# A change to a kernel

A Trainium2 kernel in raw Bass. Each change is traced through the code before it is run; then its result is given, and at the end why.

## The inputs

From the reference program:

~~~python
kernel_name = 'mk_flamingo_gated_d2_seqx_r4_f0cb65'
~~~

The reference program's inputs, by name, type and shape:

~~~text
x: float32 [16, 100, 256]
ctx_1024: float32 [16, 361, 256]
mask_Bx1xSxS2_bk1: bool [16, 1, 100, 361]
g_xattn: float32 [2]
g_ffn: float32 [2]
L0_xattn_Wq: float32 [256, 256]
L0_xattn_bq: float32 [256]
L0_xattn_Wk: float32 [256, 256]
L0_xattn_bk: float32 [256]
L0_xattn_Wv: float32 [256, 256]
L0_xattn_bv: float32 [256]
L0_xattn_Wo: float32 [256, 256]
L0_xattn_bo: float32 [256]
L0_ffn_W_gate_router: float32 [256, 8]
L0_ffn_expert_bias: float32 [8]
L0_ffn_Wg: float32 [8, 256, 192]
L0_ffn_Wu: float32 [8, 256, 192]
L0_ffn_Wd: float32 [8, 192, 256]
L0_ffn_Wg_s: float32 [256, 192]
L0_ffn_Wu_s: float32 [256, 192]
L0_ffn_Wd_s: float32 [192, 256]
L1_xattn_W_q: float32 [256, 256]
L1_xattn_W_k: float32 [256, 256]
L1_xattn_W_v: float32 [256, 256]
L1_xattn_W_o: float32 [256, 256]
L1_xattn_b_o: float32 [256]
L1_ffn_gate_W: float32 [8, 256]
L1_ffn_gate_b: float32 [8]
L1_ffn_wi_W: float32 [1024, 256]
L1_ffn_wi_b: float32 [1024]
L1_ffn_wo_W: float32 [256, 1024]
L1_ffn_wo_b: float32 [256]
L1_ffn_lora_A: float32 [8, 4, 256]
L1_ffn_lora_B: float32 [8, 1024, 4]
~~~

## The kernel

This version passes the check below. Parts that the changes do not touch are left out, as marked.

~~~python
import concourse.bass as bass
from concourse import mybir
from contextlib import ExitStack
F32 = mybir.dt.float32
F32R = mybir.dt.float32r
BF16 = mybir.dt.bfloat16
U8 = mybir.dt.uint8
U32 = mybir.dt.uint32
ALU = mybir.AluOpType
ACT = mybir.ActivationFunctionType
AX = mybir.AxisListType
B, S, S2, D, H = 16, 100, 361, 256, 16
HD = D // H
P = 128
KT = D // P
HH = H // KT
GB = 4
NG = B // GB
GT = GB * S
NKT = -(-S2 // P)
KROWS = [min(P, S2 - t * P) for t in range(NKT)]
# ... lines 22 to 30 stand in the diff
E1, R1, F1 = 8, 4, 1024
NFT1 = F1 // P
EPS = 1e-5
ROUTE_EPS = 1e-20
MASKED = -1e15
SCALE = float(HD) ** -0.5
KPART = [0, 1, 2, 0, 1, 0]
QPART = [0, 0, 0, 1, 1, 2]
NST = len(KPART)
KRUNS = [(0, 3), (3, 2), (5, 1)]
SROWS = NST * HD
MROWS = 2
KSROWS = SROWS + MROWS
def build(nc, io, out):
    ctx = ExitStack()
    with ctx:
        def sb(name, shape, dt=F32):
            return ctx.enter_context(nc.sbuf_tensor(name, shape, dt))
        def sem(name):
            return ctx.enter_context(nc.semaphore(name))
        def dram(name, shape, dt):
            return nc.dram_tensor(name, shape, dt, kind="Internal").ap()
        ps = ctx.enter_context(nc.psum_tensor("ps", [P, 8, 512], F32))
        x_sb = sb("x_sb", [S, B, D])
        ident = sb("ident", [P, P])
        iota8 = sb("iota8", [S, E])
        w_attn = [{n: sb(f"w{n}{l}", [P, KT, D]) for n in "qkvo"} for l in range(2)]
        bq4 = [sb(f"bq4_{l}", [P, KT]) for l in range(2)]
# ... lines 59 to 62 left out
        stat = sb("stat", [S, B, 6])
        mean_var = sb("mean_var", [S, B, 2])
        var_eps = sb("var_eps", [S, B])
        rstd = sb("rstd", [S, B])
        neg_half = sb("neg_half", [S, B])
        xn = sb("xn", [S, GB, D])
        xT = sb("xT", [P, KT, B * S])
        scr_q = dram("scr_q", [NST, KT, P, B * S], BF16)
        scr_k = dram("scr_k", [2, NST, KT, P, S2], BF16)
        scr_ones = dram("scr_ones", [MROWS, H * S2 + NKT * P - S2], BF16)
        scr_pad = dram("scr_pad", [SROWS, NKT * P - S2], BF16)
# ... lines 74 to 78 left out
        s_x = [sem(f"x_loaded{g}") for g in range(NG)]
        s_wa = [{n: sem(f"attn{l}_w{n}") for n in "kqvo"} for l in range(2)]
        s_wq = [sem(f"wq_scaled{l}") for l in range(2)]
# ... lines 82 to 89 stand in the diff
              "mhi", "msplit", "mT", "mp", "sT", "exp", "pv", "o_copied", "oT", "rec", "on", "onv", "onT", "onT_copied", "wo",
              "addb", "x")
        sa = [{n: sem(f"a{l}_{n}") for n in AN if l == 0 or n not in ("bias", "biasT", "onv")} for l in range(2)]
# ... lines 93 to 96 left out
        s0 = {n: sem(f"f0_{n}") for n in ("lgT", "lg_copied", "lg", "sc", "rt", "wT", "wT_copied", "w_stored", "w_bc",
                                          "g", "u", "silu", "gu", "h", "y", "y_copied", "yT", "x",
                                          "whi", "wlo", "xh", "xl", "hi", "lo")}
        s1 = {n: sem(f"f1_{n}") for n in ("lgT", "lg_copied", "lg", "rt", "rT", "rT_copied", "h_ready", "h", "y",
                                          "y_copied", "yT", "x", "whi", "wlo", "xh", "xl", "hi", "lo", "rTl")}
        s_ones = sem("ones_kept")
        s_rows = sem("stack_rows_restored")
        s_vones = sem("value_ones_restored")
        s_out = sem("out_stored")
        GA = E1 * R1 + E1
        T = {}
        def overlay(place, *groups):
            base, end = nc.sbuf_base, nc.sbuf_base
            for group in groups:
                with ExitStack() as scope:
                    for name, shape, dt in group:
                        T[name] = scope.enter_context(nc.sbuf_tensor(name, shape, dt))
# ... lines 114 to 145 left out
        kp, kr, lgT, yT, prob, wbc, xh, xl = (T[n] for n in ("kp", "kr", "lgT", "yT", "prob", "wbc", "xh", "xl"))
        qr, qp, gu, hh, hlo, hhi, KS, QS, masku, maskTu, biasq, biasT = (
# ... lines 148 to 151 left out
        Wg, Wu, Wd, Wgh, Wuh, Wdh, Wgl, Wul, Wdl = (T[f"W{n}{part}"] for part in ("", "h", "l") for n in "gud")
# ... lines 153 to 162 left out
        Wr = asb("Wr", [P, KT, E])
# ... lines 164 to 175 left out
        WgA = asb("WgA", [P, KT, GA])
# ... lines 177 to 187 left out
            return sum(1 + (t * P // F != (t * P + P - 1) // F) for t in range(i - 1))
# ... lines 189 to 195 stand in the diff
        block = ctx.enter_context(nc.Block())
        @block.sync
        def _(sp):
# ... lines 199 to 204 left out
            def mask_load(n, p, fresh):
                if not fresh:
                    sp.wait_ge(sa[0]["biasT"], START + n - 1)
                    sp.sem_inc(s_held, 1)
                sp.dma_start(masku[p][:, :], io["mask"][n]).then_inc(s_mask[p], 16)
# ... lines 210 to 221 stand in the diff
                a, d = sa[l], sd
                if half == 0:
                    sp.wait_ge(d["kst"][p], 16 * len(KRUNS) * (idx + 1))
# ... lines 225 to 231 left out
            def q_load(l, n, p, half):
                hs = slice(half * HH, (half + 1) * HH)
                sp.dma_start(QS[p][0:SROWS, hs, :],
                             scr_q[:, :, :, bass.ds(n * S, S)].rearrange("j k (d h) n -> (j k d) h n", h=H)[:, hs]).then_inc(sd["kload"][half][p], 16)
# ... lines 236 to 244 stand in the diff
                for g in range(NG):
                    sp.dma_start(x_sb[:, g * GB:(g + 1) * GB, :],
                                 io["x"][g * GB:(g + 1) * GB].rearrange("b s d -> s b d")).then_inc(s_x[g], 16)
            def small_vectors():
# ... lines 249 to 252 left out
                sp.dma_start(gates[:, 2:4], io["g_ffn"].partition_broadcast(P)).then_inc(s_const, 16)
                sp.dma_start(iota8[:, :], io["iota8"].partition_broadcast(S)).then_inc(s_const, 16)
                sp.dma_start(ebias[:, :], io["L0_ffn_expert_bias"].partition_broadcast(S)).then_inc(s_const, 16)
# ... lines 256 to 262 stand in the diff
                        sp.dma_start(w[:, k, F:FTOT].rearrange("p (e f) -> p e f", e=E),
                                     io[ro][:, k * P:(k + 1) * P].rearrange("e p f -> p e f")).then_inc(s_wf[0], 16)
# ... lines 265 to 283 left out
            def attn(l):
# ... lines 285 to 290 left out
                if l == 0:
                    for n in range(2):
                        mask_load(n, n, True)
# ... lines 294 to 301 stand in the diff
                    for p in range(2):
                        sp.dma_start(KS[p][SROWS:KSROWS, :], scr_ones).then_inc(s_rows, 16)
                        sp.dma_start(KS[p][0:SROWS, H * S2:], scr_pad).then_inc(s_rows, 16)
# ... lines 305 to 312 stand in the diff
                    q_load(l, 0, 0, half)
                q_store(l, 1)
# ... lines 315 to 346 left out
        def _(pool):
            nc.gpsimd.memset(neg_half[:, :], -0.5).then_inc(s_setup, 1)
# ... lines 349 to 361 stand in the diff
                pool.sem_inc(s_held, 1)
# ... lines 363 to 372 left out
            def k3(l, n):
                a = sa[l]
                pool.wait_ge(a["k2"], START + n + 1)
                nc.gpsimd.tensor_tensor(kp[:, 2, :, :], kr[:, :, :], kp[:, 1, :, :], ALU.subtract).then_inc(a["k3"], 1)
            def attn(l):
                def split_q(g):
                    u = g % 2
                    q = sq[u]
                    pool.wait_ge(q["q2"], START + l * JQ + g // 2 + 1)
                    nc.gpsimd.tensor_tensor(qp[u][:, 2, :, :], qr[u][:, :, :], qp[u][:, 1, :, :], ALU.subtract).then_inc(q["q3"], 1)
                if l == 0:
# ... lines 384 to 398 stand in the diff
                    bias(0, 0, 0, True)
# ... lines 400 to 406 left out
                with pool.Fori(0, B // 2 - 1) as i:
                    for u in range(2):
                        n = 2 * i + u + 2
                        k3(l, n)
# ... lines 411 to 420 stand in the diff
                    pool.wait_ge(s0["y"], START + NFT0 * g + i - 1)
# ... lines 422 to 427 left out
                    else:
                        half = F * (e + 1) - (i - 2) * P
                        nc.gpsimd.tensor_tensor(hh[i % 2][0:half, :], gu[i % 2][0:half, :], wbc[0:half, e, :],
                                                ALU.mult).then_inc(s0["h"], 1)
# ... lines 432 to 440 stand in the diff
            act.dma_start(w0[0][:, :, :], io["L0_xattn_Wk"].rearrange("(k p) n -> p k n", p=P)).then_inc(s_wa[0]["k"], 16)
            act.dma_start(bk[0][:, :], io["L0_xattn_bk"]).then_inc(s_bias, 16)
            act.dma_start(bq4[0][:, :], io["L0_xattn_bq"]).then_inc(s_bias, 16)
            act.dma_start(ident[:, :], io["ident"]).then_inc(s_ident, 16)
            act.dma_start(w0[1][:, :, :], io["L0_xattn_Wq"].rearrange("(k p) n -> p k n", p=P)).then_inc(s_wa[0]["q"], 16)
            act.dma_start(w0[2][:, :, :], io["L0_xattn_Wv"].rearrange("(k p) n -> p k n", p=P)).then_inc(s_wa[0]["v"], 16)
# ... lines 447 to 465 stand in the diff
                act.wait_ge(q["stored"], START + 16 * NST * (l * JQ + j))
# ... lines 467 to 470 left out
            def q_second(l, g):
                u, j = g % 2, g // 2
# ... lines 473 to 482 stand in the diff
                    act.wait_ge(d["kst"][stored[0]], 16 * len(KRUNS) * stored[1])
# ... lines 484 to 489 left out
            def v_copy(l, n, p, part):
                a = sa[l]
                act.wait_ge(a["v_ready"], START + 2 * n + part + 1)
                if part == 0:
                    nc.scalar.activation(V1[p][:, 0:2, :, 0:HD],
                                         ps[:, 4, :].rearrange("p (t h e) -> p t h e", t=2, h=H), ACT.Copy).then_inc(a["v_copied"], 1)
                else:
                    nc.scalar.activation(V1[p][0:KROWS[2], 2, :, 0:HD],
                                         ps[0:KROWS[2], 5, 0:D].rearrange("p (h e) -> p h e", h=H), ACT.Copy).then_inc(a["v_copied"], 1)
# ... lines 499 to 523 left out
            def step(l, b, u, i, has_o, has_k, has_2, has_b):
# ... lines 525 to 530 left out
                exps(l, b, 1, range(NKT))
# ... lines 532 to 538 stand in the diff
                if has_k:
# ... lines 540 to 543 left out
            def attn(l):
                if l == 1:
# ... lines 546 to 565 stand in the diff
                    act.wait_ge(s_const, NCONST)
# ... lines 567 to 576 left out
                with act.Fori(1, B // 2 - 2) as i:
                    for u in range(2):
# ... lines 579 to 585 stand in the diff
                act.wait_ge(s[ups], START + count * g)
# ... lines 587 to 601 stand in the diff
                rows = tile_rows0(i)
                act.wait_ge(s0["y"], START + NFT0 * g + max(i - 1, 0))
# ... lines 604 to 608 left out
            def group0(g, first, last):
                for i in range(NFT0):
                    rows = tile_rows0(i)
                    act.wait_ge(s0["g"], START + NFT0 * g + i + 1)
                    act.wait_ge(s0["gu"], START + NFT0 * g + max(i - 1, 0))
# ... lines 614 to 619 stand in the diff
                                             ACT.Copy).then_inc(s0["wT_copied"], 1)
                hidden_high(NFT0 - 1, g)
                if not last:
                    tokens_high(s0, g + 1, "u", NFT0)
                act.wait_ge(s0["y"], START + NFT0 * (g + 1))
                nc.scalar.activation(yT[:, :, :], ps[:, 4:4 + KT, 0:GT], ACT.Copy).then_inc(s0["y_copied"], 1)
# ... lines 626 to 631 stand in the diff
            act.dma_start(BT[:, :], io["loraBT"]).then_inc(s_wf[1], 16)
            attn(1)
            act.wait_ge(sa[1]["x"], START + B)
# ... lines 635 to 644 stand in the diff
            def group1(g, last):
                for i in range(NFT1):
# ... lines 647 to 657 left out
            with act.Fori(0, NG - 1) as g:
                group1(g, False)
# ... lines 660 to 666 stand in the diff
            def stats(p, b, done, count):
                dve.wait_ge(done, START + count)
                dve.sem_inc(s_held, 1)
                nc.vector.bn_stats(stat[:, b, :], x_sb[:, b, :]).then_inc(sn["stat"], 1)
            def stats_end(p, b0, b1):
# ... lines 672 to 686 stand in the diff
                dve.wait_ge(q["q3"], START + l * JQ + j)
                for m in range(KT):
                    dve.wait_ge(q["q1"], START + KT * (l * JQ + j) + m + 1)
                    nc.vector.scalar_tensor_tensor(qr[u][:, m, :], ps[:, QBANK[g] + m, 0:GT], bq4[l][:, m:m + 1], qp[u][:, 0, m, :],
                                                   ALU.add, ALU.subtract).then_inc(q["rest1"], 1)
# ... lines 692 to 741 left out
            def k_rest(l, n, m):
                a = sa[l]
                if m == 0:
                    dve.wait_ge(a["k3"], START + n)
                dve.wait_ge(a["k1"], START + KT * n + m + 1)
                nc.vector.scalar_tensor_tensor(kr[:, m, :], ps[:, 4 + m, 0:S2], bk[l][:, m:m + 1], kp[:, 0, m, :],
                                               ALU.add, ALU.subtract).then_inc(a["k_rest1"], 1)
            def maxima(l, n, p, h0, h1, banks):
                a = sa[l]
                if h0 == 0:
                    if l == 0:
                        dve.wait_ge(a["bias"], START + n + 1)
                        dve.sem_inc(s_held, 1)
                    dve.wait_ge(a["mT"], START + n)
                    dve.sem_inc(s_held, 1)
                for h in range(h0, h1):
                    if l == 0:
                        dve.wait_ge(a["s_ready"], START + H * n + h + 1)
                        dve.sem_inc(s_held, 1)
                        nc.vector.tensor_tensor_reduce(ps[0:S, banks[h % len(banks)], 0:S2], ps[0:S, banks[h % len(banks)], 0:S2], biasq[p][:, :], 1.0,
                                                       -3.0e38, ALU.add, ALU.max, mx[:, h:h + 1]).then_inc(a["max"], 1)
                    else:
                        dve.wait_ge(a["s_ready"], START + H * n + h + 1)
                        nc.vector.reduce_max(mx[:, h:h + 1], ps[0:S, banks[h % len(banks)], 0:S2], axis=AX.X).then_inc(a["max"], 1)
# ... lines 766 to 797 left out
            def step(l, b, u, i, has_o, has_k, has_2, has_b):
# ... lines 799 to 813 left out
# ... lines 814 to 831 stand in the diff
# ... lines 832 to 834 left out
                with dve.Fori(1, B // 2 - 2) as i:
# ... lines 836 to 853 stand in the diff
# ... lines 854 to 858 left out
            def hidden_low(s, i, count, rows):
                dve.wait_ge(s["hi"], START + count + i + 1)
                nc.vector.tensor_tensor(hlo[i % 2][0:rows, :], hh[i % 2][0:rows, :], hhi[i % 2][0:rows, :].bitcast(F32),
# ... lines 862 to 868 stand in the diff
# ... lines 869 to 885 left out
            def group0(g, last):
                for i in range(NFT0):
                    rows = tile_rows0(i)
                    dve.wait_ge(s0["silu"], START + NFT0 * g + i + 1)
                    dve.wait_ge(s0["u"], START + NFT0 * g + i + 1)
                    if i < 2:
                        dve.wait_ge(s0["y"], START + NFT0 * g)
                        dst = hh[i % 2]
                    else:
                        dve.wait_ge(s0["h"], START + scaled(NFT0 - 1) * g + scaled(max(i - 2, 1)))
                        dst = gu[i % 2]
                    nc.vector.tensor_tensor(dst[0:rows, :], ps[0:rows, 2 + i % 2, 0:GT], sg[i % 2][0:rows, :],
# ... lines 898 to 903 stand in the diff
                residual(s0, 0, g)
            with dve.Fori(0, NG - 1) as g:
                group0(g, False)
            stats_end(Q1, 0, B - GB)
            group0(NG - 1, True)
            stats_end(Q1, B - GB, B)
# ... lines 910 to 916 stand in the diff
# ... lines 917 to 929 left out
            group1(NG - 1, True)
# ... lines 931 to 964 stand in the diff
# ... lines 965 to 975 left out
            def project_v(l, n, p, t, k, last_k):
                a = sa[l]
                if t != 1 and k == 0:
                    pe.wait_ge(a["k_rest1"], START + KT * last_k + t // 2 + 1)
                dst = ps[0:KROWS[t], 4 + t // 2, (t % 2) * D:(t % 2 + 1) * D]
                x = mm(dst, cT[p][:, k, t * P:t * P + KROWS[t]], w_attn[l]["v"][:, k, :],
                       start=k == 0, stop=k == KT - 1)
                if t > 0 and k == KT - 1:
                    x.then_inc(a["v_ready"], 1)
# ... lines 985 to 1041 left out
            def step(l, b, u, i, has_o, has_k, has_2, has_b):
# ... lines 1043 to 1064 left out
                weigh(l, b, u, 0)
# ... lines 1066 to 1071 stand in the diff
                        if has_b:
                            project_v(l, b + 1, 1 - u, t, k, b + 2 if has_2 else B - 1)
                        if k == t % 2:
                            next_score(9 + t)
                next_score(12)
# ... lines 1077 to 1087 stand in the diff
                weigh(l, b, u, 3)
                if has_k:
                    project_k(l, b + 3, 1 - u, i + 1 + u, 1)
            def attn(l):
# ... lines 1092 to 1131 stand in the diff
                step(l, 0, 0, l * IB, False, True, True, True)
# ... lines 1133 to 1137 left out
                    step(l, b, b % 2, b // 2 + l * IB, True, b + 3 < B, b + 2 < B, b + 1 < B)
# ... lines 1139 to 1144 stand in the diff
                for t in range(GB):
                    for k in range(KT):
                        x = nc.tensor.transpose(ps[0:S, 6 + t // 2, (t % 2) * D + k * P:(t % 2) * D + (k + 1) * P],
                                                yT[:, k, t * S:(t + 1) * S], ident[:, :])
# ... lines 1149 to 1161 stand in the diff
            x.then_inc(s0["lg"], 1)
# ... lines 1163 to 1186 left out
            def down0(i, g):
# ... lines 1188 to 1191 left out
                for m in range(KT):
                    cols = slice(m * P, (m + 1) * P)
# ... lines 1194 to 1202 stand in the diff
                    if i > 1:
# ... lines 1204 to 1219 stand in the diff
                if b % HH == HH - 1:
# ... lines 1221 to 1271 left out
def kernel(**inputs):
# ... lines 1273 to 1298 left out
    arrays, io = {}, {}
# ... lines 1300 to 1302 left out
        io[n] = nc.dram_tensor(f"in_{n}", v.shape, mybir.dt.from_np(v.dtype), kind="ExternalInput").ap()
# ... lines 1304 to 1307 left out
~~~

## The check

Each version is built for the chip and then run in the instruction-level simulator with its race detector on. The run must end, and the outputs must be finite and agree with the reference within bounds. A version can fail by a data race, a semaphore race, a deadlock, NaN or inf, wrong values, a read of memory that it has not written, or a refusal by the build. The simulator fills memory that was never written with NaN and refuses most reads of bytes that still belong to an earlier tile.

## Change 1, to the kernel above

~~~diff
--- before.py
+++ after.py
@@ -22,9 +22,8 @@
 HQ = 4
 NHG = H // HQ
 SBANKS = (2, 3)
-SBANKS0 = (2, 3, 6, 7)
-QBANK = (0, 2, 0, 0)
-Q3_AT = (5, 10)
+SBANKS0 = (2, 3, 0, 1)
+QBANK = (0, 2, 0, 6)
 E, F = 8, 192
 FTOT = F + E * F
 NFT0 = -(-F // P) + E * F // P
@@ -82,8 +81,12 @@
         s_wf = [sem(f"ffn_weights{l}") for l in range(2)]
         s_setup = sem("setup_vec")
         s_gates = sem("gates_ready")
+        s_wr = sem("router_loaded")
         Q0, F0, Q1, F1N = range(4)
-        sn = {n: sem(f"norm_{n}") for n in ("stat", "mv", "veps", "rstd", "xn", "xnT", "xT0", "xT1")}
+        NBANKS = ((6, 2), (2,), (6,), (2,))
+        GE = NG - 1
+        NORM_AT = (4, 7, 10)
+        sn = {n: sem(f"norm_{n}") for n in ("stat", "mv", "veps", "rstd", "xn", "xnT", "xT")}
         sq = [{n: sem(f"q_{n}{u}") for n in ("ready", "q1", "rest1", "q2", "q3", "stored")} for u in range(2)]
         JQ = NG // 2
         AN = ("k_ready", "k1", "k_rest1", "k2", "k3", "v_ready", "v_copied", "bias", "biasT", "s_ready", "max",
@@ -189,7 +192,7 @@
         def tile_col0(i):
             return i * P if i < 2 else F + (i - 2) * P
         NCONST = 16 * 9
-        NSETUP = 8
+        NSETUP = 7
         s_held = sem("held_waits")
         START = 1
         COUNTED = [v for d in (sn, *sq, sa[0], s0, sa[1], s1) for v in d.values()]
@@ -210,12 +213,17 @@
                 sp.dma_start(maskTu[p][:, :, :], io["maskT"][n]).then_inc(s_mask[p], 16)
             def k_store(l, n, p, idx):
                 a, d = sa[l], sd
-                sp.wait_ge(a["k3"], START + n + 1)
                 if idx > 0 if isinstance(idx, int) else True:
                     for half in range(2):
                         sp.wait_ge(d["kload"][half][p], 32 * idx)
-                sp.sem_inc(s_held, 1)
-                for j, parts in KRUNS:
+                for j, parts in reversed(KRUNS):
+                    if parts == 1:
+                        sp.wait_ge(a["k1"], START + KT * (n + 1))
+                    elif parts == 2:
+                        sp.wait_ge(a["k2"], START + n + 1)
+                    else:
+                        sp.wait_ge(a["k3"], START + n + 1)
+                    sp.sem_inc(s_held, 1)
                     sp.dma_start(scr_k[p, j:j + parts].rearrange("j k p n -> p (j k) n"),
                                  kp[:, 0:parts, :, :].rearrange("p j k n -> p (j k) n")).then_inc(d["kst"][p], 16)
             def k_load(l, n, p, idx, half, fresh):
@@ -236,9 +244,13 @@
             def q_store(l, g):
                 u = g % 2
                 q = sq[u]
-                sp.wait_ge(q["q3"], START + l * JQ + g // 2 + 1)
-                sp.sem_inc(s_held, 1)
                 for r in range(NST):
+                    if QPART[r] == 0:
+                        sp.wait_ge(q["q1"], START + KT * (l * JQ + g // 2 + 1))
+                    elif QPART[r] == 1:
+                        sp.wait_ge(q["q2"], START + l * JQ + g // 2 + 1)
+                    else:
+                        sp.wait_ge(q["q3"], START + l * JQ + g // 2 + 1)
                     sp.dma_start(scr_q[r, :, :, g * GT:(g + 1) * GT].rearrange("k p n -> p k n"),
                                  qp[u][:, QPART[r], :, :]).then_inc(q["stored"], 16)
             def x_load():
@@ -256,7 +268,7 @@
                 sp.dma_start(gb_b[:, :], io["L1_ffn_gate_b"].partition_broadcast(S)).then_inc(s_const, 16)
                 sp.dma_start(wob[:, :], io["L1_ffn_wo_b"]).then_inc(s_const, 16)
             def later_weights():
-                sp.dma_start(Wr[:, :, :], io["L0_ffn_W_gate_router"].rearrange("(k p) e -> p k e", p=P)).then_inc(s_wf[0], 16)
+                sp.dma_start(Wr[:, :, :], io["L0_ffn_W_gate_router"].rearrange("(k p) e -> p k e", p=P)).then_inc(s_wr, 16)
                 for w, sh, ro in ((Wg, "L0_ffn_Wg_s", "L0_ffn_Wg"), (Wu, "L0_ffn_Wu_s", "L0_ffn_Wu")):
                     sp.dma_start(w[:, :, 0:F], io[sh].rearrange("(k p) f -> p k f", p=P)).then_inc(s_wf[0], 16)
                     for k in range(KT):
@@ -294,8 +306,10 @@
                     small_vectors()
                     sp.wait_ge(s_started, 1)
                     sp.wait_ge(s_setup, NSETUP)
-                    sp.dma_start(scr_ones, KS[0][SROWS:KSROWS, :]).then_inc(s_ones, 16)
-                    sp.dma_start(scr_pad, KS[0][0:SROWS, H * S2:]).then_inc(s_ones, 16)
+                    sp.dma_start(KS[0][SROWS:KSROWS, :], KS[1][SROWS:KSROWS, :]).then_inc(s_rows, 16)
+                    sp.dma_start(KS[0][0:SROWS, H * S2:], KS[1][0:SROWS, H * S2:]).then_inc(s_rows, 16)
+                    sp.dma_start(scr_ones, KS[1][SROWS:KSROWS, :]).then_inc(s_ones, 16)
+                    sp.dma_start(scr_pad, KS[1][0:SROWS, H * S2:]).then_inc(s_ones, 16)
                 if l == 1:
                     sp.wait_ge(s0["y"], START + NFT0 * NG)
                     sp.wait_ge(s_ones, 32)
@@ -305,8 +319,8 @@
                 k_store(l, 0, 0, l * IB)
                 for half in range(2):
                     k_load(l, 0, 0, l * IB, half, True)
+                q_store(l, 0)
                 ctx_load(l, 2, 0, False)
-                q_store(l, 0)
                 k_store(l, 1, 1, l * IB)
                 sp.wait_ge(sq[0]["stored"], START + 16 * NST * (l * JQ + 1))
                 for half in range(2):
@@ -349,13 +363,12 @@
             for c in COUNTED:
                 pool.sem_inc(c, START)
             pool.sem_inc(s_started, 1)
-            def norm(p):
-                pool.wait_ge(sn["mv"], START + B * (p + 1))
-                nc.gpsimd.tensor_scalar(var_eps[:, :], mean_var[:, :, 1], EPS, None, ALU.add).then_inc(sn["veps"], 1)
-                pool.wait_ge(sn["veps"], START + p + 1)
-                for g in range(NG):
-                    t = slice(g * GB, (g + 1) * GB)
-                    nc.gpsimd.tensor_tensor(rstd[:, t], var_eps[:, t], neg_half[:, t], ALU.pow).then_inc(sn["rstd"], 1)
+            def norm(p, g):
+                t = slice(g * GB, (g + 1) * GB)
+                pool.wait_ge(sn["mv"], START + B * p + GB * (g + 1))
+                nc.gpsimd.tensor_scalar(var_eps[:, t], mean_var[:, t, 1], EPS, None, ALU.add).then_inc(sn["veps"], 1)
+                pool.wait_ge(sn["veps"], START + NG * p + g + 1)
+                nc.gpsimd.tensor_tensor(rstd[:, t], var_eps[:, t], neg_half[:, t], ALU.pow).then_inc(sn["rstd"], 1)
             def bias(n, p, idx, fresh):
                 a, d = sa[0], sd
                 pool.wait_ge(s_mask[p], 32 * (idx + 1))
@@ -384,15 +397,17 @@
                     nc.gpsimd.memset(KS[1][:, :], 1.0).then_inc(s_setup, 1)
                     for p in range(2):
                         nc.gpsimd.memset(V1[p][:, :, :, :], 1.0).then_inc(s_setup, 1)
-                    norm(Q0)
+                    for g in range(NG):
+                        norm(Q0, g)
                     k3(l, 0)
+                    split_q(0)
                 else:
                     pool.wait_ge(s0["y"], START + NFT0 * NG)
                     for p in range(2):
                         nc.gpsimd.memset(V1[p][:, :, :, HD:HD + 1], 1.0).then_inc(s_vones, 1)
-                    norm(Q1)
                     k3(l, 0)
-                split_q(0)
+                    split_q(0)
+                    norm(Q1, GE)
                 k3(l, 1)
                 split_q(1)
                 if l == 0:
@@ -411,10 +426,12 @@
                         if l == 0:
                             bias(n, u, i + 1, False)
                             biasT_(n, u, False)
+                for g in range(GE):
+                    norm(2 * l + 1, g)
             attn(0)
             pool.wait_ge(sa[0]["x"], START + B)
-            norm(F0)
-            with pool.Fori(0, NG) as g:
+            norm(F0, GE)
+            def scale_hidden(g):
                 pool.wait_ge(s0["w_bc"], START + 16 * (g + 1))
                 for i in range(2, NFT0):
                     pool.wait_ge(s0["gu"], START + NFT0 * g + i + 1)
@@ -432,9 +449,14 @@
                         pool.wait_ge(s0["h"], START + own + 1)
                         nc.gpsimd.tensor_tensor(hh[i % 2][half:P, :], gu[i % 2][half:P, :], wbc[half:P, e + 1, :],
                                                 ALU.mult).then_inc(s0["h"], 1)
+            with pool.Fori(0, NG - 1) as g:
+                scale_hidden(g)
+            for g in range(GE):
+                norm(Q1, g)
+            scale_hidden(NG - 1)
             attn(1)
             pool.wait_ge(sa[1]["x"], START + B)
-            norm(F1N)
+            norm(F1N, GE)
         @block.scalar
         def _(act):
             w0 = [w_attn[0][n] for n in "kqvo"]
@@ -447,19 +469,14 @@
             act.dma_start(w0[3][:, :, :], io["L0_xattn_Wo"].rearrange("(k p) n -> p k n", p=P)).then_inc(s_wa[0]["o"], 16)
             act.wait_ge(s_started, 1)
             act.wait_ge(s_bias, 32)
-            def norm(p):
-                with act.Fori(0, NG // 2) as j:
-                    for u in range(2):
-                        g = 2 * j + u
-                        act.wait_ge(sn["xnT"], START + GB + B * p + GB * (g + 1))
-                        nc.scalar.activation(xT[:, :, bass.ds(g * GT, GT)], ps[:, 2 * u:2 * u + KT, 0:GT],
-                                             ACT.Copy).then_inc(sn[f"xT{u}"], 1)
+            nc.scalar.activation(bq4[0][:, :], bq4[0][:, :], ACT.Copy, scale=SCALE).then_inc(s_wq[0], 1)
+            def norm(p, g):
+                act.wait_ge(sn["xnT"], START + GB + B * p + GB * (g + 1))
+                bank = NBANKS[p][g % len(NBANKS[p])]
+                nc.scalar.activation(xT[:, :, g * GT:(g + 1) * GT], ps[:, bank:bank + KT, 0:GT], ACT.Copy).then_inc(sn["xT"], 1)
             def scale_q(l):
                 act.wait_ge(s_wa[l]["q"], 16)
                 nc.scalar.activation(w_attn[l]["q"][:, :, :], w_attn[l]["q"][:, :, :], ACT.Copy, scale=SCALE).then_inc(s_wq[l], 1)
-                if l == 0:
-                    nc.scalar.activation(bq4[0][:, :], bq4[0][:, :], ACT.Copy, scale=SCALE).then_inc(s_wq[l], 1)
-                    act.wait_ge(s_wq[l], 2)
             def q_first(l, g):
                 u, j = g % 2, g // 2
                 q = sq[u]
@@ -473,10 +490,9 @@
                 q = sq[u]
                 act.wait_ge(q["rest1"], START + KT * (l * JQ + j + 1))
                 nc.scalar.activation(qp[u][:, 1, :, :], qr[u][:, :, :], ACT.Copy).then_inc(q["q2"], 1)
-            def copy_logits(s, n):
-                for g in range(NG):
-                    act.wait_ge(s["lgT"], START + g + 1)
-                    nc.scalar.activation(lgT[0:n, g * GT:(g + 1) * GT], ps[0:n, 4 + g, 0:GT], ACT.Copy).then_inc(s["lg_copied"], 1)
+            def copy_logits(s, n, g):
+                act.wait_ge(s["lgT"], START + g + 1)
+                nc.scalar.activation(lgT[0:n, g * GT:(g + 1) * GT], ps[0:n, 4 + g % 2, 0:GT], ACT.Copy).then_inc(s["lg_copied"], 1)
             def k_first(l, n, m, stored):
                 a, d = sa[l], sd
                 if m == 0 and stored is not None:
@@ -532,7 +548,11 @@
                 if has_b:
                     for part in range(2):
                         v_copy(l, b + 1, 1 - u, part)
+                else:
+                    norm(2 * l + 1, 0)
                 exps(l, b, 2, range(NKT))
+                if not has_b:
+                    norm(2 * l + 1, 1)
                 exps(l, b, 3, range(NKT))
                 if has_b:
                     max_load(l, b + 1, 1 - u, (u, i + 1))
@@ -546,20 +566,30 @@
                     act.wait_ge(s0["w_stored"], START + 16)
                 for m in range(KT):
                     k_first(l, 0, m, (1, IB) if l else None)
-                scale_q(l)
+                if l == 0:
+                    scale_q(l)
                 k_second(l, 0)
                 if l == 0:
                     act.wait_ge(s_setup, NSETUP)
-                for part in range(2):
-                    v_copy(l, 0, 0, part)
-                norm(2 * l)
+                    for part in range(2):
+                        v_copy(l, 0, 0, part)
+                    norm(Q0, 0)
+                    norm(Q0, 1)
                 q_first(l, 0)
                 q_second(l, 0)
+                if l == 0:
+                    norm(Q0, 2)
+                    norm(Q0, 3)
+                else:
+                    for part in range(2):
+                        v_copy(l, 0, 0, part)
                 for m in range(KT):
                     k_first(l, 1, m, (0, l * IB + 1))
                 k_second(l, 1)
                 q_first(l, 1)
                 q_second(l, 1)
+                if l == 1:
+                    norm(Q1, GE)
                 if l == 0:
                     act.wait_ge(s_ident, 16)
                     nc.scalar.activation(ident_bf[:, :], ident[:, :], ACT.Copy).then_inc(s_gates, 1)
@@ -579,7 +609,12 @@
                         step(l, 2 * i + u, u, i + l * IB, True, True, True, True)
                 for b in range(B - 4, B):
                     step(l, b, b % 2, b // 2 + l * IB, True, b + 3 < B, b + 2 < B, b + 1 < B)
+                s, n = ((s0, E), (s1, GA))[l]
+                norm(2 * l + 1, 2)
+                for g in range(2):
+                    copy_logits(s, n, g)
                 copy_on(l, B - 1)
+                copy_logits(s, n, 2)
             def high(s, dst, src):
                 nc.scalar.activation(dst, src, ACT.Copy).then_inc(s["whi"], 1)
             def tokens_high(s, g, ups, count):
@@ -587,15 +622,16 @@
                 nc.scalar.activation(xh[:, :, :], xT[:, :, bass.ds(g * GT, GT)], ACT.Copy).then_inc(s["xh"], 1)
             attn(0)
             act.wait_ge(sa[0]["x"], START + B)
-            act.wait_ge(s_wf[0], 16 * 10)
+            act.wait_ge(s_wf[0], 16 * 9)
             for w, wh in ((Wg, Wgh), (Wu, Wuh)):
                 for k in range(KT):
                     high(s0, wh[:, k, :], w[:, k, :])
+                if w is Wg:
+                    norm(F0, GE)
+                    copy_logits(s0, E, GE)
+            tokens_high(s0, 0, "u", NFT0)
             for rows, t in ((P, slice(0, 1)), (F - P, slice(1, 2)), (P, slice(2, NFT0))):
                 high(s0, Wdh[0:rows, t, :], Wd[0:rows, t, :])
-            norm(F0)
-            copy_logits(s0, E)
-            tokens_high(s0, 0, "u", NFT0)
             act.wait_ge(s0["lg"], START + 1)
             nc.scalar.activation(sc[:, :, :], ps[0:S, 6, 0:B * E], ACT.Sigmoid).then_inc(s0["sc"], 1)
             def hidden_high(i, g):
@@ -614,6 +650,8 @@
                     nc.scalar.activation(sg[i % 2][0:rows, :], ps[0:rows, i % 2, 0:GT], ACT.Silu).then_inc(s0["silu"], 1)
                     if i > 0:
                         hidden_high(i - 1, g)
+                    if last and i - 1 in NORM_AT:
+                        norm(Q1, NORM_AT.index(i - 1))
                     if i == 1 and first:
                         act.wait_ge(s0["wT"], START + 1)
                         nc.scalar.activation(wT.rearrange("e (g n) -> e g n", g=NG), ps[0:E, 4:4 + NG, 0:GT],
@@ -626,6 +664,7 @@
             group0(0, True, False)
             with act.Fori(1, NG - 1) as g:
                 group0(g, False, False)
+            scale_q(1)
             group0(NG - 1, False, True)
             act.dma_start(wiT[:, :, :], io["wiT"].rearrange("(k p) n -> p k n", p=P)).then_inc(s_wf[1], 16)
             act.dma_start(woT[:, :, :], io["woT"].rearrange("(t p) n -> p t n", p=P)).then_inc(s_wf[1], 16)
@@ -635,10 +674,10 @@
             act.wait_ge(s_wf[1], 16 * 6)
             high(s1, wih[:, :, :], wiT[:, :, :])
             high(s1, BTh[:, :], BT[:, :])
+            norm(F1N, GE)
+            copy_logits(s1, GA, GE)
+            tokens_high(s1, 0, "h_ready", NFT1)
             high(s1, woh[:, :, :], woT[:, :, :])
-            norm(F1N)
-            copy_logits(s1, GA)
-            tokens_high(s1, 0, "h_ready", NFT1)
             act.wait_ge(s1["rT"], START + 1)
             nc.scalar.activation(rTh[:, :].rearrange("e (g n) -> e g n", g=NG), ps[0:E1 * R1, 4:4 + NG, 0:GT],
                                  ACT.Copy).then_inc(s1["rT_copied"], 1)
@@ -660,7 +699,6 @@
             group1(NG - 1, True)
         @block.vector
         def _(dve):
-            nc.vector.memset(KS[0][:, :], 1.0).then_inc(s_setup, 1)
             nc.vector.memset(bq4[1][:, :], 0.0).then_inc(s_setup, 1)
             nc.vector.memset(bk[1][:, :], 0.0).then_inc(s_setup, 1)
             nc.vector.memset(ps[:, 6, :], 0.0).then_inc(s_setup, 1)
@@ -672,15 +710,15 @@
                 dve.wait_ge(sn["stat"], START + B * p + b1)
                 for b in range(b0, b1):
                     nc.vector.bn_aggr(mean_var[:, b, :], stat[:, b, :]).then_inc(sn["mv"], 1)
-            def norm(p):
-                with dve.Fori(0, NG) as g:
-                    dve.wait_ge(sn["rstd"], START + NG * p + g + 1)
-                    dve.sem_inc(s_held, 1)
-                    for t in range(GB):
-                        b = g * GB + t
-                        dve.wait_ge(sn["xnT"], START + B * p + b + 1)
-                        nc.vector.tensor_scalar(xn[:, t, :], x_sb[:, b, :], mean_var[:, bass.ds(b, 1), 0], rstd[:, bass.ds(b, 1)],
-                                                ALU.subtract, ALU.mult).then_inc(sn["xn"], 1)
+            def norm(p, g):
+                dve.wait_ge(sn["rstd"], START + NG * p + g + 1)
+                if p > 0:
+                    dve.wait_ge((sa[0], s0, sa[1])[p - 1]["x"], START + GB * (g + 1))
+                for t in range(GB):
+                    b = g * GB + t
+                    dve.wait_ge(sn["xnT"], START + B * p + b + 1)
+                    nc.vector.tensor_scalar(xn[:, t, :], x_sb[:, b, :], mean_var[:, b, 0:1], rstd[:, b:b + 1],
+                                            ALU.subtract, ALU.mult).then_inc(sn["xn"], 1)
             def q_rest(l, g):
                 u, j = g % 2, g // 2
                 q = sq[u]
@@ -814,18 +852,31 @@
                 if has_k:
                     k_rest(l, b + 3, 0)
             def attn(l):
-                for m in range(KT):
-                    k_rest(l, 0, m)
-                norm(2 * l)
-                q_rest(l, 0)
+                if l == 0:
+                    stats_x(0)
+                    stats_x(1)
+                    norm(Q0, 0)
+                    stats_x(2)
+                    norm(Q0, 1)
+                    for m in range(KT):
+                        k_rest(l, 0, m)
+                    stats_x(3)
+                    norm(Q0, 2)
+                    q_rest(l, 0)
+                    norm(Q0, 3)
+                else:
+                    for m in range(KT):
+                        k_rest(l, 0, m)
+                    q_rest(l, 0)
+                    norm(Q1, GE)
                 for m in range(KT):
                     k_rest(l, 1, m)
                 q_rest(l, 1)
                 k_rest(l, 2, 0)
                 q_rest(l, 2)
-                maxima(l, 0, 0, 0, Q3_AT[1] + 3, SBANKS0)
+                maxima(l, 0, 0, 0, H // 2, SBANKS0)
                 q_rest(l, 3)
-                maxima(l, 0, 0, Q3_AT[1] + 3, H, SBANKS0)
+                maxima(l, 0, 0, H // 2, H, SBANKS0)
                 split_max(l, 0)
                 if l == 0:
                     dve.wait_ge(s_const, NCONST)
@@ -836,18 +887,24 @@
                     for u in range(2):
                         step(l, 2 * i + u, u, i + l * IB, True, True, True, True)
                 for b in range(B - 4, B):
+                    if b == B - 1:
+                        norm(2 * l + 1, 0)
                     step(l, b, b % 2, b // 2 + l * IB, True, b + 3 < B, b + 2 < B, b + 1 < B)
-                stats_end(2 * l + 1, 0, B - 1)
+                    if b == B - 3:
+                        stats_end(2 * l + 1, 0, GE * GB)
+                norm(2 * l + 1, 1)
+                norm(2 * l + 1, 2)
+                stats_end(2 * l + 1, GE * GB, B - 1)
                 divide(l, B - 1)
                 add_bias(l, B - 1)
                 add_attention(l, B - 1)
                 stats_end(2 * l + 1, B - 1, B)
+            def stats_x(g):
+                dve.wait_ge(s_x[g], 16)
+                for b in range(g * GB, (g + 1) * GB):
+                    nc.vector.bn_stats(stat[:, b, :], x_sb[:, b, :]).then_inc(sn["stat"], 1)
+                stats_end(Q0, g * GB, (g + 1) * GB)
             dve.wait_ge(s_started, 1)
-            for g in range(NG):
-                dve.wait_ge(s_x[g], 16)
-                for t in range(GB):
-                    x = nc.vector.bn_stats(stat[:, g * GB + t, :], x_sb[:, g * GB + t, :]).then_inc(sn["stat"], 1)
-            stats_end(Q0, 0, B)
             def low(s, whole, dst, src, hi):
                 dve.wait_ge(s["whi"], START + whole)
                 nc.vector.tensor_tensor(dst, src, hi.bitcast(F32), ALU.subtract).then_inc(s["wlo"], 1)
@@ -862,7 +919,7 @@
                                         ALU.subtract).then_inc(s["lo"], 1)
             attn(0)
             dve.wait_ge(sa[0]["x"], START + B)
-            norm(F0)
+            norm(F0, GE)
             n = 0
             for w, wh, wl in ((Wg, Wgh, Wgl), (Wu, Wuh, Wul)):
                 for k in range(KT):
@@ -898,6 +955,8 @@
                                             ALU.mult).then_inc(s0["gu"], 1)
                     if i > 0:
                         hidden_low(s0, i - 1, NFT0 * g, tile_rows0(i - 1))
+                    if last and i + 1 in NORM_AT:
+                        norm(Q1, NORM_AT.index(i + 1))
                 hidden_low(s0, NFT0 - 1, NFT0 * g, P)
                 if not last:
                     tokens_low(s0, g + 1)
@@ -910,7 +969,7 @@
             dve.wait_ge(s0["x"], START + B)
             attn(1)
             dve.wait_ge(sa[1]["x"], START + B)
-            norm(F1N)
+            norm(F1N, GE)
             low(s1, 1, wil[:, :, :], wiT[:, :, :], wih[:, :, :])
             low(s1, 2, BTl[:, :], BT[:, :], BTh[:, :])
             tokens_low(s1, 0)
@@ -931,34 +990,40 @@
         @block.tensor
         def _(pe):
             mm = nc.tensor.matmul
-            def norm(p):
-                if p == Q0:
-                    pe.sem_inc(sn["xnT"], GB)
-                with pe.Fori(0, NG // 2) as j:
-                    for u in range(2):
-                        g = 2 * j + u
-                        pe.wait_ge(sn[f"xT{u}"], START + JQ * p + j)
-                        for t in range(GB):
-                            pe.wait_ge(sn["xn"], START + B * p + GB * g + t + 1)
-                            for k in range(KT):
-                                x = nc.tensor.transpose(ps[:, 2 * u + k, t * S:(t + 1) * S], xn[:, t, k * P:(k + 1) * P], ident[0:S, 0:S])
-                            x.then_inc(sn["xnT"], 1)
-            def normed(p):
-                for u in range(2):
-                    pe.wait_ge(sn[f"xT{u}"], START + JQ * (p + 1))
+            def norm(p, g):
+                banks = NBANKS[p]
+                if g >= len(banks):
+                    pe.wait_ge(sn["xT"], START + NG * p + g + 1 - len(banks))
+                for t in range(GB):
+                    pe.wait_ge(sn["xn"], START + B * p + GB * g + t + 1)
+                    for k in range(KT):
+                        x = nc.tensor.transpose(ps[:, banks[g % len(banks)] + k, t * S:(t + 1) * S],
+                                                xn[:, t, k * P:(k + 1) * P], ident[0:S, 0:S])
+                    x.then_inc(sn["xnT"], 1)
             def project_q(l, g, m):
                 q = sq[g % 2]
-                if g >= 2:
-                    pe.wait_ge(sq[0]["rest1"], START + KT * (l * JQ + g - 1))
+                if m == 0:
+                    pe.wait_ge(sn["xT"], START + NG * 2 * l + (NG if l == 0 and g == 1 else g + 1))
+                    if g == 2:
+                        pe.wait_ge(sq[0]["rest1"], START + KT * (l * JQ + 1))
                 for k in range(KT):
                     x = mm(ps[:, QBANK[g] + m, 0:GT], w_attn[l]["q"][:, k, m * P:(m + 1) * P],
                            xT[:, k, g * GT:(g + 1) * GT], start=k == 0, stop=k == KT - 1)
                 x.then_inc(q["ready"], 1)
-            def logits(s, w, n):
-                for g in range(NG):
-                    for k in range(KT):
-                        x = mm(ps[0:n, 4 + g, 0:GT], w[:, k, :], xT[:, k, g * GT:(g + 1) * GT], start=k == 0, stop=k == KT - 1)
-                    x.then_inc(s["lgT"], 1)
+            def logits(l, g):
+                s, w, n = ((s0, Wr, E), (s1, WgA, GA))[l]
+                if g == 0 and l == 0:
+                    pe.wait_ge(s_wr, 16)
+                elif g == 0:
+                    pe.wait_ge(s_wf[1], 16 * 6)
+                pe.wait_ge(sn["xT"], START + NG * (2 * l + 1) + g + 1)
+                if g >= 2:
+                    pe.wait_ge(s["lg_copied"], START + g - 1)
+                else:
+                    pe.wait_ge(sa[l]["v_copied"], START + 2 * B)
+                for k in range(KT):
+                    x = mm(ps[0:n, 4 + g % 2, 0:GT], w[:, k, :], xT[:, k, g * GT:(g + 1) * GT], start=k == 0, stop=k == KT - 1)
+                x.then_inc(s["lgT"], 1)
             def project_k(l, n, p, idx, m):
                 a, d = sa[l], sd
                 if m == 0:
@@ -1066,6 +1131,8 @@
                 next_score(7)
                 if has_o:
                     project_o(l, b - 1)
+                if not has_b:
+                    norm(2 * l + 1, 0)
                 next_score(8)
                 for t in range(NKT):
                     for k in range(KT):
@@ -1077,11 +1144,17 @@
                 for t in range(NKT):
                     score_T(l, b, u, 2, t)
                     next_score(13 + t)
+                if not has_b:
+                    norm(2 * l + 1, 1)
+                    logits(l, 0)
                 weigh(l, b, u, 1)
                 for t in range(NKT):
                     score_T(l, b, u, 3, t)
                     if t == 1 and has_b:
                         turn_max(l, b + 1, b)
+                if not has_b:
+                    norm(2 * l + 1, 2)
+                    logits(l, 1)
                 if has_k:
                     project_k(l, b + 3, 1 - u, i + 1 + u, 0)
                 weigh(l, b, u, 2)
@@ -1092,40 +1165,49 @@
                 pe.wait_ge(s_wa[l]["k"], 16)
                 for m in range(KT):
                     project_k(l, 0, 0, l * IB, m)
-                pe.wait_ge(s_wa[l]["v"], 16)
-                for t in range(NKT):
-                    for k in range(KT):
-                        project_v(l, 0, 0, t, k, 0)
-                norm(2 * l)
-                pe.wait_ge(s_wq[l], 1)
-                normed(2 * l)
-                for m in range(KT):
-                    project_q(l, 0, m)
+                def values():
+                    pe.wait_ge(s_wa[l]["v"], 16)
+                    for t in range(NKT):
+                        for k in range(KT):
+                            project_v(l, 0, 0, t, k, 0)
+                def queries(g):
+                    for m in range(KT):
+                        project_q(l, g, m)
+                if l == 0:
+                    values()
+                    pe.wait_ge(s_setup, NSETUP)
+                    norm(Q0, 0)
+                    norm(Q0, 1)
+                pe.wait_ge(s_wq[l], 2 - l)
+                queries(0)
+                if l == 0:
+                    norm(Q0, 2)
+                    norm(Q0, 3)
+                else:
+                    values()
                 for m in range(KT):
                     project_k(l, 1, 1, l * IB, m)
-                for m in range(KT):
-                    project_q(l, 1, m)
+                queries(1)
+                if l == 1:
+                    norm(Q1, GE)
                 for m in range(KT):
                     project_k(l, 2, 0, 1 + l * IB, m)
-                for m in range(KT):
-                    project_q(l, 2, m)
+                queries(2)
+                queries(3)
                 pe.wait_ge(s_wa[l]["o"], 16)
                 pe.wait_ge(sq[1]["rest1"], START + KT * (l * JQ + 1))
-                if l == 0:
-                    pe.wait_ge(s_setup, NSETUP)
                 pe.sem_inc(sa[l]["exp"], 2)
                 pe.sem_inc(sa[l]["pv"], NHG)
                 for half in range(2):
                     pe.wait_ge(sd["kload"][half][0], 32 * (l * IB + 1))
                 for h in range(H):
+                    if h == 2:
+                        pe.wait_ge(sq[0]["rest1"], START + KT * JQ * (l + 1))
                     score(l, 0, 0, h, SBANKS0)
-                    if h in Q3_AT:
-                        project_q(l, 3, Q3_AT.index(h))
+                pe.wait_ge(sq[1]["rest1"], START + KT * JQ * (l + 1))
                 turn_max(l, 0, None)
-                for u in range(2):
-                    pe.wait_ge(sq[u]["rest1"], START + KT * JQ * (l + 1))
+                pe.wait_ge(s_rows, 32 if l == 0 else 32 + 64)
                 if l == 1:
-                    pe.wait_ge(s_rows, 64)
                     pe.wait_ge(s_vones, 2)
                 if l == 0:
                     pe.wait_ge(s_gates, 1)
@@ -1139,6 +1221,7 @@
                 turn_o(l, B - 1, B - 1)
                 turn_on(l, B - 1)
                 project_o(l, B - 1)
+                logits(l, 2)
             def turn_y(s, g, copies):
                 pe.wait_ge(s["y_copied"], START + copies * (g + 1))
                 pe.wait_ge(s["x"], START + GB * g)
@@ -1149,13 +1232,13 @@
                     if t % 2:
                         x.then_inc(s["yT"], 1)
             pe.wait_ge(s_started, 1)
+            pe.sem_inc(sn["xnT"], GB)
             pe.wait_ge(s_ident, 16)
             attn(0)
             pe.wait_ge(sa[0]["x"], START + B)
-            pe.wait_ge(s_wf[0], 16 * 10)
-            norm(F0)
-            normed(F0)
-            logits(s0, Wr, E)
+            pe.wait_ge(s_wf[0], 16 * 9)
+            norm(F0, GE)
+            logits(0, GE)
             pe.wait_ge(s0["lg_copied"], START + NG)
             for b in range(B):
                 x = nc.tensor.transpose(ps[0:S, 6, b * E:(b + 1) * E], lgT[0:E, b * S:(b + 1) * S], ident[0:E, 0:E])
@@ -1194,9 +1277,13 @@
                     x = split_mm(ps[:, 4 + m, 0:GT], (Wdh[0:rows, i, cols], Wdl[0:rows, i, cols]),
                                  (hhi[i % 2][0:rows, :], hlo[i % 2][0:rows, :]), i == 0, i == NFT0 - 1)
                 x.then_inc(s0["y"], 1)
-            def group0(g, first):
+            def group0(g, first, last):
                 for i in range(NFT0):
                     up0(i, g)
+                    if last and i in NORM_AT:
+                        if i == NORM_AT[0]:
+                            pe.wait_ge(s0["x"], START + GB * (NG - 1))
+                        norm(Q1, NORM_AT.index(i))
                     if first and i == 1:
                         spread_weights()
                         pe.wait_ge(s0["wlo"], START + 7)
@@ -1204,16 +1291,18 @@
                         down0(i - 2, g)
                 down0(NFT0 - 2, g)
                 down0(NFT0 - 1, g)
+                if last:
+                    pe.wait_ge(sn["xT"], START + NG * Q1 + GE)
                 turn_y(s0, g, 1)
             pe.wait_ge(s0["wlo"], START + 4)
-            group0(0, True)
-            with pe.Fori(1, NG) as g:
-                group0(g, False)
+            group0(0, True, False)
+            with pe.Fori(1, NG - 1) as g:
+                group0(g, False, False)
+            group0(NG - 1, False, True)
             attn(1)
             pe.wait_ge(sa[1]["x"], START + B)
-            norm(F1N)
-            normed(F1N)
-            logits(s1, WgA, GA)
+            norm(F1N, GE)
+            logits(1, GE)
             pe.wait_ge(s1["lg_copied"], START + NG)
             for b in range(B):
                 x = nc.tensor.transpose(ps[0:S, 6 + b // HH, (b % HH) * GA:(b % HH + 1) * GA], lgT[:, b * S:(b + 1) * S], ident[0:GA, 0:GA])
~~~

### Trace

1. The diff in order:
- `SBANKS0` becomes (2,3,0,1), `QBANK` (0,2,0,6), and `Q3_AT` goes. This moves the PSUM banks of the first scores and of query group 3.
- New `s_wr`, `NBANKS`, `GE`, `NORM_AT`; `xT0`/`xT1` merge into `xT`. `NSETUP` goes from 8 to 7.
- sync: `k_store` and `q_store` wait per part. Wr signals `s_wr`. KS[0]'s ones rows and pad come by DMA from KS[1], counted on `s_rows`. `q_store(l, 0)` moves ahead of `ctx_load`.
- gpsimd: `norm(p, g)` per group; `split_q(0)` moves; the hidden-scale loop loses its last trip to a separate call.
- scalar: `norm(p, g)`, bq4 scaled earlier, `copy_logits` per group on banks 4 and 5, a new attention prologue, weight counts 10 to 9.
- vector: KS[0] memset removed; `stats_x` and per-group norms interleaved with `k_rest` in `attn(0)`; norms inserted in the tail and in the FFN.
- tensor: `norm(p, g)`, `values()`, `queries(g)`, per-group logits, new waits.

2. Setup count. Vector now increments `s_setup` for bq4[1], bk[1] and `ps[:, 6, :]`, which is 3. GpSimd increments it for neg_half, KS[1] and two V1 tiles, which is 4. The sum is 7 and equals `NSETUP`.

3. KS[0] without a memset: who writes rows 96 and 97 and the pad? The sync queue waits `s_setup` at 7, so KS[1] is set, then issues two DMAs of 16 each on `s_rows`. PE waits `s_rows` at 32 in layer 0 and at 96 in layer 1 (32 + 2*2*16) after the first scores. The body of `score` is left out, so whether it reads only rows 0:96 is not visible. The count itself agrees.

4. Per-part stores. `KRUNS` reversed gives (5,1), (3,2), (0,3). One part needs only `kp[:,0]`, so `k1` at START+2(n+1) covers it. Two parts need `k2`, three need `k3`. `QPART` 0, 1, 2 map to q1, q2, q3 likewise. Each later part is derived through the earlier one (q1, then rest1, q2, q3), so the thresholds match the bytes read.

5. Weight counts. `s_wf[0]` loses exactly one DMA (Wr), so 10 becomes 9, and Wr has its own semaphore, waited at 16 in `logits(0, 0)`. This agrees.

6. Layer 0 prologue, PE order, as printed: `project_k(0, 0, ...)` for both m; then `values()`; then `pe.wait_ge(s_setup, NSETUP)`; then `norm(Q0, 0)` and `norm(Q0, 1)`; then `queries(0)`.
In `values()`, `project_v(0, 0, 0, t, k, 0)` at t=0, k=0 executes `pe.wait_ge(a["k_rest1"], START + KT * last_k + t // 2 + 1)`. With last_k = 0 the threshold is 1 + 0 + 0 + 1 = 2. The semaphore starts at START = 1 from the gpsimd loop over `COUNTED`, so one `k_rest` must finish on vector.

7. Layer 0 prologue, vector order: `stats_x(0)`, `stats_x(1)`, `norm(Q0, 0)`, `stats_x(2)`, `norm(Q0, 1)`, and only then `k_rest(0, 0, m)`. Can vector reach `k_rest`?
`norm(Q0, 0)`: rstd needs START+1. GpSimd waits mv at START+4, given by `stats_x(0)`, then veps, then pow; this is met. For b = 0..3 the wait is `xnT` at START+b+1, at most 5. The value is START plus PE's `pe.sem_inc(sn["xnT"], GB)` = 1 + 4 = 5. It passes.
`norm(Q0, 1)`: rstd at START+2 follows from `stats_x(1)`. For t=0, b=4 the wait is `xnT` at 1 + 0 + 4 + 1 = 6. The value is 5. One more increment must come from `x.then_inc(sn["xnT"], 1)`, which stands only in PE's `norm`.

8. Does PE give that increment before it needs `k_rest1`? PE's first `norm(Q0, 0)` stands after `values()` in the same instruction stream. `values()` begins by waiting for `k_rest1` at 2. So PE waits for vector's `k_rest(0, 0, 0)`, which stands behind `norm(Q0, 1)`, which waits for PE's first transpose, which stands behind `values()`.
A possible escape would be reordering. The Trainium skill's tensor-engine page says that only LDWEIGHTS is pulled ahead, while matmuls stay in program order and the vector engine is strict FIFO. A semaphore wait written with `wait_ge` on the engine's own stream also holds what follows it.

9. Another escape: does something else raise either semaphore? `k_rest1` is incremented only by the `scalar_tensor_tensor` in `k_rest`; `COUNTED` adds START once, already included. `xnT` gets START, GB and the transposes. The GB increment moved from the old `norm(p == Q0)` to before `attn(0)` and is still given once, so the value stays 5. In the old code vector ran both `k_rest` calls ahead of `norm`, which kept `values()` free to go.

10. Consequences on the other engines: scalar finishes `k_first` and `k_second` at most, then stops in `v_copy(0, 0, 0, 0)` for `v_ready`, which PE never gives. Its `norm(Q0, 0)` copy stands after that. GpSimd can finish rstd for groups 0 and 1, then waits mv at START+12. `stats_x(2)` precedes the stuck norm on vector, so group 2 passes, and group 3 stops at START+16. None of these can raise `xnT` or `k_rest1`.

11. Layer 1 prologue, for comparison: vector runs `k_rest`, `q_rest(1, 0)`, then `norm(Q1, GE)`; PE runs `queries(0)`, `values()`, `project_k`, `queries(1)`, `norm(Q1, GE)`. The cycle of step 8 is absent there, but the run never arrives.

12. Bank reuse. Query 2 in banks 0 and 1 waits `rest1` of query 0; query 3 moves to banks 6 and 7, whose group 2 norm copy is waited through `xT`. Scores into banks 0 and 1 wait `rest1` of query 2 at h == 2. Nothing here precedes the stall.

13. Forecast: the cycle between PE's `values()` and vector's `norm(Q0, 1)` is fixed by the program order of two in-order streams and holds on every schedule, near the start of layer 0. The run should stop with PE at `k_rest1` and vector at `xnT`.

Verdict before the run: it deadlocks (chance of passing: 3 in 100).

### Result

The version deadlocked.

~~~text
DeadlockException: Deadlock detected!
simulate(): machine quiescent with 40 timeline(s) still parked — deadlock:
  core 0 I-1188: parked on SemWait { wait: SyncWait { sync_type: semaphore, id: 144, ant_name: Some("a0_k_rest1"), wait_mode: sem_ge_imm, wait_value: Some(3), wait_reg: None }, receive_overhead_ns: 8 }
  core 0 I-2867: parked on SemWait { wait: SyncWait { sync_type: semaphore, id: 128, ant_name: Some("norm_xnT"), wait_mode: sem_ge_imm, wait_value: Some(6), wait_reg: None }, receive_overhead_ns: 7 }
  core 0 I-5087: parked on SemWait { wait: SyncWait { sync_type: semaphore, id: 144, ant_name: Some("a0_k_rest1"), wait_mode: sem_ge_imm, wait_value: Some(2), wait_reg: None }, receive_overhead_ns: 29 }
[cut]
~~~

## Trying a fix

Step 8 found it. In the cut message I-5087 is PE at `a0_k_rest1` 2, and I-2867 is vector at `norm_xnT` 6; I-1188, at `a0_k_rest1` 3, is likely scalar's `k_second`. Vector must issue `k_rest` before `norm(Q0, 1)`; PE's order can stay.

~~~diff
--- before.py
+++ after.py
@@ -858,7 +858,7 @@
                     norm(Q0, 0)
                     stats_x(2)
-                    norm(Q0, 1)
                     for m in range(KT):
                         k_rest(l, 0, m)
+                    norm(Q0, 1)
                     stats_x(3)
                     norm(Q0, 2)
~~~

`norm(Q0, 0)` passes on the initial `xnT` of 5, so vector reaches `k_rest` without a transpose. That frees `values()`, then PE's `norm(Q0, 0)` raises `xnT` to 9 for group 1. Group 2 needs group 1's transposes, which precede `queries(0)`; group 3 follows `q_rest(l, 0)`. No count or space changes. The remaining risk is a later fault in the tail norms, the moved banks or the last FFN group, which the stall hid. Chance of passing: 80 in 100.

The patched version passed the check.

The pass confirms that the swap of `norm(Q0, 1)` and the two `k_rest` calls ends the deadlock, and no later fault appeared; the patched version was not run on a chip. It cures the cycle. Group 1's normalisation now stands behind the K remainders on vector, so that overlap is given up. "Vector must issue `k_rest` before `norm(Q0, 1)`" holds only with PE's order kept: by the printed waits, PE's setup wait and `norm(Q0, 0)` ahead of `values()` would also open it, untested.

## Why change 1 failed

The deciding rule, from the code, is that two in-order streams hang when each waits for a count that the other gives only behind its own wait. Before the change, vector ran both `k_rest` calls ahead of the whole `norm`, so `values()` was always released. The Trainium skill's tensor-engine page keeps MATMULs in program order and the vector engine strict FIFO, so a chip would hang too (not run).

The trace in hindsight. The forecast was right, by the right cause; steps 6 to 8 decided it.

Step 10 is likely false in "scalar finishes `k_first` and `k_second` at most, then stops in `v_copy(0, 0, 0, 0)`". The parked wait I-1188 asks for START + KT, which fits `k_second`, and that call stands before `v_copy`. The message does not name the engine and the body of `k_second` is left out, so this stays a likely reading. It does not affect the cycle.

Step 3 left open whether `score` reads the rows that DMA fills. The patched version keeps those lines and passes, so the check found no fault in that order, though whether `score` reads those rows is still not printed; the same pass covers the bank moves in step 12.

To carry over. When a prologue is split into per-group steps interleaved on two in-order queues, list each queue's waits in order and count the starting credit: with a one-group credit, the second group's wait must not stand ahead of work that the other queue needs before its first group.
